# Second pass: the convolution matmuls split into 64×64 array tiles that skip structural zero weight blocks

A Trainium2 kernel in Tile, reviewed for correctness before it was run.

## The reference

~~~python
import numpy as np
import jax
import jax.numpy as jnp
def _softmax(x, axis=-1):
    return jax.nn.softmax(x, axis=axis)
def _gelu(x):
    return jax.nn.gelu(x, approximate=True)
def _silu(x):
    return jax.nn.silu(x)
def _sigmoid(x):
    return jax.nn.sigmoid(x)
def _layernorm(x, axis=-1, eps=1e-5):
    m = jnp.mean(x, axis=axis, keepdims=True)
    v = jnp.var(x, axis=axis, keepdims=True)
    return (x - m) / jnp.sqrt(v + eps)
def _scatter_add(tgt, idx, src, axis=0):
    return tgt.at[idx].add(src)
def _segment_sum(src, seg, n):
    return jax.ops.segment_sum(src, seg, n)
kernel_name = 'mk_conv_seq_d2_conv_nchw256_46142e'
def setup_inputs(seed: int = 0):
    np.random.seed(seed)
    _w = jnp.asarray
    def _rec_inputs():
        import jax
        import jax.numpy as jnp
        _gk = jax.random.key(seed)
        x = 7.22e-05 + 1 * jax.random.normal(jax.random.fold_in(_gk, 1), (8, 256, 64, 64), jnp.float32)
        return x
    x = _rec_inputs()
    def _L0_conv_setup():
        import jax, jax.numpy as jnp
        import numpy as np
        B, C, H, W = (8, 256, 64, 64)
        HEADS = 8
        R = 4
        EPS = 1e-06
        key = jax.random.key(seed)
        ks = jax.random.split(key, 6)
        s = lambda k, shape: jax.random.normal(k, shape, jnp.float32) * 0.02
        return {'x': jax.random.normal(ks[0], (B, C, H, W), jnp.float32), 'w_q': s(ks[1], (C, C)), 'w_kv': s(ks[2], (2 * C, C)), 'w_sr': s(ks[3], (C, C, R, R)), 'norm_g': jnp.ones((C,), jnp.float32), 'norm_b': jnp.zeros((C,), jnp.float32), 'w_out': s(ks[4], (C, C)), 'gamma_s': jnp.ones((1,), jnp.float32)}
    _L0_conv_all = _L0_conv_setup()
    _L0_conv_in = {k: v for k, v in _L0_conv_all.items() if k in ('w_q', 'w_kv', 'w_sr', 'norm_g', 'norm_b', 'w_out', 'gamma_s', )}
    del _L0_conv_all
    def _L1_conv_setup():
        import jax, jax.numpy as jnp
        import numpy as np
        DIM = 8
        ATT_EPS = 1e-15
        BN_EPS = 1e-06
        def _relu_linear_att(ms, H, W):
            B = ms.shape[0]
            d = DIM
            qkv = ms.reshape(B, -1, 3 * d, H * W).transpose(0, 1, 3, 2)
            q = jax.nn.relu(qkv[..., :d])
            k = jax.nn.relu(qkv[..., d:2 * d])
            v = qkv[..., 2 * d:]
            v = jnp.pad(v, ((0, 0), (0, 0), (0, 0), (0, 1)), constant_values=1.0)
            kv = jnp.einsum('bhnd,bhne->bhde', k, v)
            out = jnp.einsum('bhnd,bhde->bhne', q, kv)
            out = out[..., :-1] / (out[..., -1:] + ATT_EPS)
            return out.transpose(0, 1, 3, 2).reshape(B, -1, H, W)
        key = jax.random.key(seed)
        ks = jax.random.split(key, 6)
        B, C, H, W = (8, 256, 64, 64)
        td = 256
        return {'x': jax.random.normal(ks[0], (B, C, H, W), jnp.float32), 'w_qkv': jax.random.normal(ks[1], (3 * td, C), jnp.float32) * 0.05, 'w_dw': jax.random.normal(ks[2], (3 * td, 1, 5, 5), jnp.float32) * 0.05, 'w_pw': jax.random.normal(ks[3], (96, 8, 8), jnp.float32) * 0.05, 'w_proj': jax.random.normal(ks[4], (C, 2 * td), jnp.float32) * 0.05, 'bn_gamma': jnp.ones((C,), jnp.float32), 'bn_beta': jnp.zeros((C,), jnp.float32), 'bn_mean': jnp.zeros((C,), jnp.float32), 'bn_var': jnp.ones((C,), jnp.float32)}
    _L1_conv_all = _L1_conv_setup()
    _L1_conv_in = {k: v for k, v in _L1_conv_all.items() if k in ('w_qkv', 'w_dw', 'w_pw', 'w_proj', 'bn_gamma', 'bn_beta', 'bn_mean', 'bn_var', )}
    del _L1_conv_all
    return {
        "x": x,
        "L0_conv_w_q": _L0_conv_in["w_q"],
        "L0_conv_w_kv": _L0_conv_in["w_kv"],
        "L0_conv_w_sr": _L0_conv_in["w_sr"],
        "L0_conv_norm_g": _L0_conv_in["norm_g"],
        "L0_conv_norm_b": _L0_conv_in["norm_b"],
        "L0_conv_w_out": _L0_conv_in["w_out"],
        "L0_conv_gamma_s": _L0_conv_in["gamma_s"],
        "L1_conv_w_qkv": _L1_conv_in["w_qkv"],
        "L1_conv_w_dw": _L1_conv_in["w_dw"],
        "L1_conv_w_pw": _L1_conv_in["w_pw"],
        "L1_conv_w_proj": _L1_conv_in["w_proj"],
        "L1_conv_bn_gamma": _L1_conv_in["bn_gamma"],
        "L1_conv_bn_beta": _L1_conv_in["bn_beta"],
        "L1_conv_bn_mean": _L1_conv_in["bn_mean"],
        "L1_conv_bn_var": _L1_conv_in["bn_var"],
    }
def reference(x, L0_conv_w_q, L0_conv_w_kv, L0_conv_w_sr, L0_conv_norm_g, L0_conv_norm_b, L0_conv_w_out, L0_conv_gamma_s, L1_conv_w_qkv, L1_conv_w_dw, L1_conv_w_pw, L1_conv_w_proj, L1_conv_bn_gamma, L1_conv_bn_beta, L1_conv_bn_mean, L1_conv_bn_var):
    import jax
    import jax.numpy as jnp
    def _L0_conv_ref(x, w_q, w_kv, w_sr, norm_g, norm_b, w_out, gamma_s):
        import jax, jax.numpy as jnp
        import numpy as np
        B, C, H, W = (8, 256, 64, 64)
        HEADS = 8
        R = 4
        EPS = 1e-06
        up = x
        xr = jax.lax.conv_general_dilated(x, w_sr, window_strides=(R, R), padding='VALID', dimension_numbers=('NCHW', 'OIHW', 'NCHW'))
        mu = jnp.mean(xr, axis=1, keepdims=True)
        var = jnp.var(xr, axis=1, keepdims=True)
        xr = (xr - mu) / jnp.sqrt(var + EPS)
        xr = xr * norm_g[None, :, None, None] + norm_b[None, :, None, None]
        q = jnp.einsum('oc,bchw->bohw', w_q, up)
        kv = jnp.einsum('oc,bchw->bohw', w_kv, xr)
        k, v = jnp.split(kv, 2, axis=1)
        d = C // HEADS
        def to_tokens(t):
            b, c, hh, ww = t.shape
            return t.reshape(b, HEADS, d, hh * ww).transpose(0, 1, 3, 2)
        qh, kh, vh = (to_tokens(q), to_tokens(k), to_tokens(v))
        scale = d ** (-0.5)
        sim = jnp.einsum('bhid,bhjd->bhij', qh, kh) * scale
        attn = jax.nn.softmax(sim, axis=-1)
        out = jnp.einsum('bhij,bhjd->bhid', attn, vh)
        out = out.transpose(0, 1, 3, 2).reshape(B, C, H, W)
        out = jnp.einsum('oc,bchw->bohw', w_out, out)
        return up + gamma_s[0] * out
    def _L1_conv_ref(x, w_qkv, w_dw, w_pw, w_proj, bn_gamma, bn_beta, bn_mean, bn_var):
        import jax, jax.numpy as jnp
        import numpy as np
        DIM = 8
        ATT_EPS = 1e-15
        BN_EPS = 1e-06
        def _relu_linear_att(ms, H, W):
            B = ms.shape[0]
            d = DIM
            qkv = ms.reshape(B, -1, 3 * d, H * W).transpose(0, 1, 3, 2)
            q = jax.nn.relu(qkv[..., :d])
            k = jax.nn.relu(qkv[..., d:2 * d])
            v = qkv[..., 2 * d:]
            v = jnp.pad(v, ((0, 0), (0, 0), (0, 0), (0, 1)), constant_values=1.0)
            kv = jnp.einsum('bhnd,bhne->bhde', k, v)
            out = jnp.einsum('bhnd,bhde->bhne', q, kv)
            out = out[..., :-1] / (out[..., -1:] + ATT_EPS)
            return out.transpose(0, 1, 3, 2).reshape(B, -1, H, W)
        B, C, H, W = x.shape
        qkv = jnp.einsum('oc,bchw->bohw', w_qkv, x)
        dw = jax.lax.conv_general_dilated(qkv, w_dw, window_strides=(1, 1), padding=[(2, 2), (2, 2)], dimension_numbers=('NCHW', 'OIHW', 'NCHW'), feature_group_count=qkv.shape[1])
        G, O, I = w_pw.shape
        agg = jnp.einsum('goi,bgihw->bgohw', w_pw, dw.reshape(B, G, I, H, W)).reshape(B, G * O, H, W)
        ms = jnp.concatenate([qkv, agg], axis=1)
        att = _relu_linear_att(ms, H, W)
        p = jnp.einsum('oc,bchw->bohw', w_proj, att)
        inv = bn_gamma / jnp.sqrt(bn_var + BN_EPS)
        p = p * inv[None, :, None, None] + (bn_beta - bn_mean * inv)[None, :, None, None]
        return x + p
    def _gn(v, G=32, eps=1e-5):
        B_, C_, H_, W_ = v.shape
        g = v.reshape(B_, G, C_ // G, H_, W_)
        m = jnp.mean(g, axis=(2, 3, 4), keepdims=True)
        s = jnp.var(g, axis=(2, 3, 4), keepdims=True)
        return ((g - m) / jnp.sqrt(s + eps)).reshape(v.shape)
    def _ln_c(v, eps=1e-6):
        m = jnp.mean(v, axis=1, keepdims=True)
        s = jnp.var(v, axis=1, keepdims=True)
        return (v - m) / jnp.sqrt(s + eps)
    def _ln_t(v, eps=1e-5):
        m = jnp.mean(v, axis=-1, keepdims=True)
        s = jnp.var(v, axis=-1, keepdims=True)
        return (v - m) / jnp.sqrt(s + eps)
    def _to_tokens(v):
        B_, C_, H_, W_ = v.shape
        return v.reshape(B_, C_, H_ * W_).transpose(0, 2, 1)
    def _from_tokens(t, like):
        B_, C_, H_, W_ = like.shape
        return t.transpose(0, 2, 1).reshape(B_, C_, H_, W_)
    x = _L0_conv_ref(x, L0_conv_w_q, L0_conv_w_kv, L0_conv_w_sr, L0_conv_norm_g, L0_conv_norm_b, L0_conv_w_out, L0_conv_gamma_s)
    x = _L1_conv_ref(x, L1_conv_w_qkv, L1_conv_w_dw, L1_conv_w_pw, L1_conv_w_proj, L1_conv_bn_gamma, L1_conv_bn_beta, L1_conv_bn_mean, L1_conv_bn_var)
    return x
~~~

## The kernel before

This version passed the check below.

Parts that the change does not touch are left out, as marked.

~~~python
from contextlib import ExitStack
from types import SimpleNamespace
import concourse.bass as bass
import concourse.tile as tile
from concourse import mybir
from concourse._compat import with_exitstack
from concourse.masks import make_identity
F32 = mybir.dt.float32
AF = mybir.ActivationFunctionType
ALU = mybir.AluOpType
AX = mybir.AxisListType
P = 128
C = 256
HH = WW = 64
HW = HH * WW
R = 4
NB = HH // R
NK = NB * NB
HEADS = 8
D0 = C // HEADS
D1 = 8
NH = P // D1
KS = 5
QB = 512
NG = HW // QB
LN_EPS = 1e-6
BN_EPS = 1e-6
ATT_EPS = 1e-15
E_BUFS = 12
SUM_MAX = 1e17
INVERSE_MAX = 1e25
PW = WW + KS - 1
RS = 16
NS = HH // RS
BR = QB // WW
PE_TAPS = 6
# ... lines 37 to 53 left out
):
    nc = tc.nc
    B = x.shape[0]
    const = ctx.enter_context(tc.tile_pool(name="g_const", bufs=1))
    xpool = ctx.enter_context(tc.tile_pool(name="g_xpool", bufs=2))
    one = ctx.enter_context(tc.tile_pool(name="g_one", bufs=1))
    two = ctx.enter_context(tc.tile_pool(name="g_two", bufs=2))
    psum = ctx.enter_context(tc.tile_pool(name="g_psum", bufs=1, space=bass.MemoryType.PSUM))
    def bank(name):
        return psum.tile([P, 512], F32, tag="mm", name=name, bufs=4)
    def load_x(b):
        xt = xpool.tile([P, 2, HW], F32, tag="x", name=f"x_g")
# ... lines 66 to 70 left out
    def load(src, name):
        t = const.tile(list(src.shape), F32, tag=name, name=name)
        nc.sync.dma_start(t, src)
        return t
    wsr = const.tile([P, 2, R * R, C], F32, tag="wsr", name="wsr")
# ... lines 76 to 87 left out
    ident = const.tile([P, P], F32, tag="ident", name="ident")
    make_identity(nc, ident)
    mean_w = const.tile([P, P], F32, tag="mean_w", name="mean_w")
    nc.vector.memset(mean_w, 1.0 / C)
    mhalf = const.tile([P, 2], F32, tag="mhalf", name="mhalf")
    nc.vector.memset(mhalf, -0.5)
    wbd = const.tile([P, 6, P], F32, tag="wbd", name="wbd")
# ... lines 95 to 103 left out
    wtap = const.tile([P, 2, PE_TAPS, P], F32, tag="wtap", name="wtap")
# ... lines 105 to 107 left out
    bn = const.tile([P, 3, 2], F32, tag="bn", name="bn")
# ... lines 109 to 117 left out
    def keys_values(b, xt, kk, vv):
        taps_x = xt.rearrange("p c (i r j s) -> p c i r j s", r=R, s=R, j=WW // R)
        xr = two.tile([P, 2, NK], F32, tag="e", name=f"xr_g", bufs=4)
# ... lines 121 to 142 left out
        sq = two.tile([P, 2, NK], F32, tag="e", name=f"sq_g", bufs=4)
# ... lines 144 to 156 left out
        rstd = two.tile([P, 2, 2], F32, tag="rstd", name=f"rstd_g")
        nc.vector.tensor_scalar_add(rstd[:, 0], var[:, 0:2], LN_EPS)
        nc.gpsimd.tensor_tensor(rstd[:, 1], rstd[:, 0], mhalf, ALU.pow)
        wide = two.tile([P, 2, P], F32, tag="e", name=f"wide_g", bufs=4)
# ... lines 161 to 163 left out
        for kc in range(2):
            nc.tensor.matmul(rs[:, kc * P : (kc + 1) * P], wide[:, kc], ident, start=True, stop=True)
        yield
        for ci in range(2):
# ... lines 168 to 188 left out
    def layer0(b, xt):
        kk = one.tile([P, 2, NK], F32, tag="kk", name=f"kk_g")
        vv = one.tile([P, 2, C], F32, tag="vv", name=f"vv_g")
        yield from keys_values(b, xt, kk, vv)
        def queries(g, c):
# ... lines 194 to 202 left out
            qs = two.tile([P, QB], F32, tag="q", name=f"q_g_{g}_{c}")
            nc.scalar.mul(qs, ps, D0**-0.5)
            return qs
        def scores(w):
            g, c, h, bp = w["at"]
            rows = slice(h * D0, (h + 1) * D0)
            u = f"g_{g}_{c}_{h}_{bp}"
            sc = psum.tile([P, 2, NK], F32, tag="sc", name=f"sc_{u}", bufs=2)
            for j in range(2):
                blk = 2 * bp + j
                nc.tensor.matmul(
                    sc[:, j], w["q"][rows, blk * P : (blk + 1) * P], kk[rows, c], start=True, stop=True
                )
            nmax = two.tile([P, 2], F32, tag="nmax", name=f"nmax_{u}")
            nc.vector.tensor_reduce(nmax, sc, AX.X, ALU.max, negate=True)
            w["e"] = two.tile([P, 2, NK], F32, tag="e", name=f"e_{u}", bufs=4)
            for j in range(2):
# ... lines 220 to 226 left out
        def turned(w):
            u = "_".join(map(str, w["at"]))
            pt = bank(f"et_g_{u}").rearrange("p (k j n) -> p k j n", k=2, j=2)
            for kc in range(2):
                for j in range(2):
                    nc.tensor.transpose(pt[:, kc, j], w["e"][:, j, kc * P : (kc + 1) * P], ident)
            w["et"] = two.tile([P, 2, 2, P], F32, tag="et", name=f"et_g_{u}", bufs=3)
            nc.scalar.copy(w["et"], pt)
        def valued(w):
            g, c, h, bp = w["at"]
            if h == bp == 0:
                w["group"]["av"] = psum.tile([P, 4, 4, D0], F32, tag="av", name=f"av_g_{g}_{c}")
# ... lines 239 to 248 left out
        def normed(w):
            u = f"g_{w['at'][0]}_{w['at'][1]}"
            rsum = two.tile([P, 4, 4], F32, tag="rsum", name=f"rsum_{u}")
            nc.vector.reciprocal(rsum, w["sums"])
            tok = two.tile([P, 4, 4, D0], F32, tag="tok", name=f"tok_{u}", bufs=3)
# ... lines 254 to 257 left out
        def rows_again(g, c, tok):
# ... lines 259 to 263 left out
            a = two.tile([P, QB], F32, tag="att", name=f"att_g_{g}_{c}")
# ... lines 265 to 280 left out
        for n in range(len(order) + 6):
            if n < len(order):
                g, c, h, bp = order[n]
                if n % per == 0:
                    u = f"g_{g}_{c}"
                    sums = two.tile([P, 4, 4], F32, tag="sums", name=f"sums_{u}")
                    group = {}
                work[n] = {"at": order[n], "q": q[n // per], "sums": sums, "group": group}
                scores(work[n])
                if n % per == per - 3 and n + per < len(order):
                    q[n // per + 1] = queries(*order[n + per][:2])
            if 0 <= n - 1 < len(order):
                turned(work[n - 1])
            if 0 <= n - 2 < len(order):
                valued(work[n - 2])
                if (n - 2) % per == per - 1:
                    toks[(n - 2) // per] = normed(work[n - 2])
            if n >= 4 and (n - 4) % per == per - 1:
                i = (n - 4) // per
                att[i] = rows_again(i // 2, i % 2, toks.pop(i))
            if n >= 5 and (n - 5) % (2 * per) == 2 * per - 1:
                i = (n - 5) // (2 * per)
                added(i, [att.pop(2 * i), att.pop(2 * i + 1)])
            work.pop(n - 3, None)
            yield
    def qkv_strip(b, xt, chunk, s, made):
        u = f"g_{chunk}_{s}"
        st = two.tile([P, RS + 4, PW], F32, tag="strip", name=f"strip_{u}", bufs=4)
# ... lines 309 to 313 left out
        if s == NS - 1:
            nc.gpsimd.memset(st[:, RS + 2 :, 2 : PW - 2], 0.0)
        lo, hi = max(s * RS - 2, 0), min((s + 1) * RS + 2, HH)
        n_pieces = -(-(hi - lo) // BR)
        cuts = [lo + (hi - lo) * i // n_pieces for i in range(n_pieces + 1)]
        for r0, r1 in zip(cuts, cuts[1:]):
            ps = bank(f"qkv_{u}_{r0}")[:, : (r1 - r0) * WW]
            for ci in range(2):
# ... lines 322 to 327 left out
                )
            at = r0 - s * RS + 2
            nc.scalar.copy(
                st[:, at : at + r1 - r0, 2 : PW - 2], ps.rearrange("p (r w) -> p r w", w=WW)
            )
            yield
# ... lines 334 to 336 left out
    def depthwise(st, dw, chunk, which):
        for i, tap in enumerate(which):
            src, w = tap_view(st, tap, 0, RS), wdw[:, chunk, tap : tap + 1]
            if i == 0:
                nc.vector.tensor_scalar_mul(dw, src, w)
            else:
                nc.vector.scalar_tensor_tensor(dw, src, w, dw, ALU.mult, ALU.add)
            yield
    def inside(name, st, func):
        flat = two.tile([P, RS * WW], F32, tag="flat", name=name)
# ... lines 347 to 350 left out
    def kv_sums(b, t, s, strips, dws, sums, kvm):
        if s == 0:
            sums[t] = psum.tile([P, 2, C], F32, tag="kv", name=f"kv_g_{t}")
# ... lines 354 to 357 left out
        for i in range(n_tiles):
            u = f"g_{t}_{s}_{i}"
            pt = bank(f"kvt_{u}").rearrange("p (s k d) -> p s k d", s=2, k=2)
            for j in range(2):
                nc.tensor.transpose(pt[:, 0, j], flats[j][:, i * P : (i + 1) * P], ident)
                nc.tensor.matmul(
                    pt[:, 1, j],
                    dws[j].rearrange("p r w -> p (r w)")[:, i * P : (i + 1) * P],
                    wbd[:, 2 + 2 * j + t],
                    start=True,
                    stop=True,
                )
            kt = two.tile([P, 2, P], F32, tag="kt", name=f"kt_{u}")
            nc.scalar.activation(kt, pt[:, :, 0], AF.Relu)
            vt = two.tile([P, 2, P + 1], F32, tag="vt", name=f"vt_{u}")
# ... lines 373 to 375 left out
            for src in range(2):
                nc.tensor.matmul(
                    kv[:, src, : P + 1],
                    kt[:, src],
                    vt[:, src],
                    start=(s == 0 and i == 0 and src == 0),
                    stop=(s == NS - 1 and i == n_tiles - 1),
                    skip_group_check=True,
                )
        if s == NS - 1:
            for src in range(2):
                m = one.tile([P, P + NH], F32, tag=f"kvm{t}{src}", name=f"kvm_g_{t}_{src}")
# ... lines 388 to 391 left out
    def apply(b, s, xt, strips, dws, kvm):
        qs = {}
        for t in range(2):
            qs[t, 0] = inside(f"q0_g_{s}_{t}", strips[t], AF.Relu)
            qs[t, 1] = dws[t].rearrange("p r w -> p (r w)")
            for k in range(RS // BR):
                ps = bank(f"qa_g_{s}_{t}_{k}")
                cols = slice(k * QB, (k + 1) * QB)
                nc.tensor.matmul(ps, wbd[:, t], qs[t, 1][:, cols], start=True, stop=(PE_TAPS == 0))
                for i, tap in enumerate(pe_taps):
                    nc.tensor.matmul(
                        ps.rearrange("p (r w) -> p r w", w=WW),
                        wtap[:, t, i],
                        tap_view(strips[t], tap, k * BR, BR),
                        start=False,
                        stop=(i == PE_TAPS - 1),
                    )
                nc.scalar.activation(qs[t, 1][:, cols], ps, AF.Relu)
                yield
        for k in range(RS // BR):
            u = f"g_{s}_{k}"
            att = one.tile([P, 4, QB], F32, tag="att1", name=f"att1_{u}")
            tok = None
            for i in range(QB // P + 1):
                last, tok = tok, None
                if i < QB // P:
                    tok = two.tile([P, 2, 2, P], F32, tag="tok", name=f"tok1_{u}_{i}", bufs=3)
                    den = two.tile([P, 2, 2, 2, NH], F32, tag="den", name=f"den_{u}_{i}")
                    rows = slice(k * QB + i * P, k * QB + (i + 1) * P)
                    pns = []
                    for t in range(2):
                        pn = bank(f"n_{u}_{i}_{t}").rearrange("p (s n) -> p s n", s=2)
                        for src in range(2):
                            nc.tensor.matmul(
                                pn[:, src, : P + NH], qs[t, src][:, rows], kvm[t, src], start=True, stop=True
                            )
                        nc.vector.tensor_scalar_add(den[:, 0, t], pn[:, :, P : P + NH], ATT_EPS)
# ... lines 429 to 445 left out
            for oc in range(2):
# ... lines 447 to 451 left out
                y = two.tile([P, QB], F32, tag="y", name=f"y_{u}_{oc}")
# ... lines 453 to 458 left out
    def layer1(b, xt):
# ... lines 460 to 464 left out
        for n, (chunk, s, which) in enumerate(jobs):
            st = ready.pop()
            dw = two.tile([P, RS, WW], F32, tag="dw", name=f"dw_g_{chunk}_{s}", bufs=4)
            ahead = qkv_strip(b, xt, *jobs[n + 1][:2], ready) if n + 1 < len(jobs) else iter(())
            due = 0.0
            for i, _ in enumerate(depthwise(st, dw, chunk, which)):
                due += pace
                while due >= 1.0:
                    next(use, None)
                    due -= 1.0
                if i >= len(which) // 2 and i % 3 == 0:
                    next(ahead, None)
                yield
            steps(ahead)
            pair.append((st, dw))
            if len(pair) == 2:
# ... lines 481 to 483 left out
                if chunk >= 2:
                    use, pace = kv_sums(b, chunk % 2, s, strips, dws, sums, kvm), 0.5
                else:
                    use, pace = apply(b, s, xt, strips, dws, kvm), 0.5
            elif chunk >= 2:
# ... lines 489 to 499 left out
def first_pass(ctx: ExitStack, tc: tile.TileContext, a, fine, planes, x2d, kvd, wtd):
    nc = tc.nc
    B = a.x.shape[0]
    const = ctx.enter_context(tc.tile_pool(name="const", bufs=1))
    xpool = ctx.enter_context(tc.tile_pool(name="xpool", bufs=2))
    two = ctx.enter_context(tc.tile_pool(name="two", bufs=2))
    psum = ctx.enter_context(tc.tile_pool(name="psum", bufs=1, space=bass.MemoryType.PSUM))
    def bank(name):
        return psum.tile([P, 512], F32, tag="mm", name=name, bufs=5)
    def load(src, name):
        t = const.tile(list(src.shape), F32, tag=name, name=name)
# ... lines 511 to 513 left out
    def load_x(b):
        x_tiles[b] = xpool.tile([P, 2, HW], F32, tag="x", name=f"x_{b}")
# ... lines 516 to 528 left out
    ident = const.tile([P, P], F32, tag="ident", name="ident")
    make_identity(nc, ident)
    mean_w = const.tile([P, P], F32, tag="mean_w", name="mean_w")
    nc.vector.memset(mean_w, 1.0 / C)
    ones_w = const.tile([P, D0], F32, tag="ones_w", name="ones_w")
    nc.vector.memset(ones_w, 1.0)
    mhalf = const.tile([P, 2], F32, tag="mhalf", name="mhalf")
    nc.vector.memset(mhalf, -0.5)
    seen = const.tile([P, 4 * B * NG], F32, tag="seen", name="seen")
    vt = const.tile([P, 4, 2, 4, D0 + 1], F32, tag="vt", name="vt")
    nc.gpsimd.memset(vt[:, :, :, :, D0:], 1.0)
    kva = const.tile([P, 2, D0 + 1], F32, tag="kva", name="kva")
    def conv_weights():
        for j in (2, 4, 3, 5, 0, 1):
            n = 6 if j >= 2 else 4
            wd = two.tile([P, 16, 6, 16], F32, tag="wd", name=f"wd_{j}", bufs=1)
            nc.sync.dma_start(wd[:, :, :4], a.w_big[:, j].rearrange("p g (n f) -> p g n f", n=4))
            if n == 6:
                nc.vector.tensor_add(wd[:, :, 4:], wd[:, :, 0:4:2], wd[:, :, 1:4:2])
            for i in range(8):
                w = two.tile([P, 2, 6 * 16, D1], F32, tag="wb", name=f"wb_{j}_{i}", bufs=1)
# ... lines 550 to 559 left out
    def keys_values(b):
        xt = x_tiles[b]
        ln = lambda name: two.tile([P, 2, NK], F32, tag="ln", name=f"{name}_{b}", bufs=3)
        xr = ln("xr")
        ps = psum.tile([P, QB], F32, tag="sr", name=f"sr_{b}").rearrange("p (o k) -> p o k", o=2)
        taps = sorted((phase(dy, dx), dy * R + dx) for dy in range(R) for dx in range(R))
        for f, tap in taps:
            w = two.tile([P, 2, C], F32, tag="wsr", name=f"wsr_{b}_{f}", bufs=4)
            nc.sync.dma_start(w, a.w_sr[:, :, tap])
            for ci in range(2):
                for oc in range(2):
                    nc.tensor.matmul(
# ... lines 572 to 574 left out
                        start=(f == ci == oc == 0),
                        stop=(f == R * R - 1 and ci == 1),
                        skip_group_check=True,
                    )
            yield
# ... lines 580 to 599 left out
        rstd = two.tile([P, 2, 2], F32, tag="rstd", name=f"rstd_{b}")
# ... lines 601 to 606 left out
        for kc in range(2):
            nc.tensor.matmul(rs[:, kc * P : (kc + 1) * P], wide[:, kc, :P], ident, start=True, stop=True)
        for ci in range(2):
            nc.vector.tensor_mul(xr[:, ci], xr[:, ci], rs)
# ... lines 611 to 614 left out
        kk = two.tile([P, 2, NK], F32, tag="kk", name=f"kk_{b}")
        vv = two.tile([P, 2, C], F32, tag="vv", name=f"vv_{b}")
# ... lines 617 to 633 left out
    def queries(b, s, c):
# ... lines 635 to 643 left out
        qs = two.tile([P, QB], F32, tag="q", name=f"q_{b}_{s}_{c}")
        nc.scalar.copy(qs, ps)
        return qs
    def scores(b, s, c, kc, qs):
        scs = [bank(f"sc_{b}_{s}_{c}_{kc}_{h}") for h in range(4)]
        for h in range(4):
            rows = slice(h * D0, (h + 1) * D0)
            nc.tensor.matmul(
                scs[h], kks[b][rows, c, kc * P : (kc + 1) * P], qs[rows], start=True, stop=True
            )
        es = []
        for h in range(4):
            e = two.tile([P, QB], F32, tag="e", name=f"e_{b}_{s}_{c}_{kc}_{h}", bufs=E_BUFS)
# ... lines 657 to 660 left out
    def valued(b, s, c, kc, es):
        if kc == 0:
            sums["av"] = psum.tile([P, QB], F32, tag="av", name=f"av_{b}_{s}_{c}")
# ... lines 664 to 675 left out
    def counted(b, s, c, es):
        sums["den"] = psum.tile([P, QB], F32, tag="den", name=f"den_{b}_{s}_{c}")
        for h in range(4):
            nc.tensor.matmul(sums["den"][h * D0 : (h + 1) * D0], ones_w, es[h], start=True, stop=True)
    def normed(b, s, c):
        av, den = sums["av"], sums["den"]
        i = 2 * ((b * NG + s) * 2 + c)
        att = two.tile([P, QB], F32, tag="att", name=f"att_{b}_{s}_{c}", bufs=4)
        r = two.tile([P, QB], F32, tag="rden", name=f"rden_{b}_{s}_{c}")
# ... lines 685 to 699 left out
    def new_stage(b, s):
        st = two.tile([P, 6, 2, NB + 1, NB + 1], F32, tag="stage", name=f"stage_{b}_{s}")
        row, col = (0 if s // 4 else NB), (0 if s // 2 % 2 else NB)
        v = st.rearrange("p j f y x -> p (j f) y x")
        nc.gpsimd.memset(v[:, :, row], 0.0)
# ... lines 705 to 709 left out
    def qkv(b, s, st, j):
# ... lines 711 to 722 left out
        else:
            if j == 2:
                flats[b, s] = two.tile([P, 4, QB], F32, tag="flat", name=f"flat_{b}_{s}", bufs=1)
            flat = flats[b, s][:, j - 2]
            if j % 2:
                nc.vector.tensor_copy(flat, ps)
            else:
                nc.scalar.copy(flat, ps)
            nc.vector.tensor_copy(dst, flat.rearrange("p (f y x) -> p f y x", f=2, y=NB))
# ... lines 732 to 737 left out
    def turned(b, s, i):
# ... lines 739 to 741 left out
        if i == 0:
            kts[b, s] = two.tile([P, 4, 2, P], F32, tag="kt", name=f"kt_{b}_{s}", bufs=1)
        nc.scalar.activation(kts[b, s][:, i], pt[:, 0:2], AF.Relu)
        nc.vector.tensor_copy(vt[:, i, :, :, :D0], pt[:, 2:4].rearrange("p t (j d) -> p t j d", j=4))
    def summed(b, s):
        kt = kts.pop((b, s))
        kv = bank(f"kv_{b}_{s}")[:, : 2 * (D0 + 1)].rearrange("p (t e) -> p t e", t=2)
        for i in range(4):
            for t in range(2):
                for j in range(4):
                    cols = slice(j * D0, (j + 1) * D0)
                    nc.tensor.matmul(
# ... lines 754 to 757 left out
                        stop=(i == 3),
                        skip_group_check=True,
                    )
        if s == 0:
            nc.vector.tensor_copy(kva, kv)
        else:
            nc.vector.tensor_add(kva, kva, kv)
        if s == NG - 1:
            m = two.tile([P, 2, P + NH], F32, tag="kvm", name=f"kvm_{b}", bufs=1)
# ... lines 767 to 794 left out
    for n in range(n_all + 7):
        m = n - 1
        if n < n_all:
            b, s, c, kc = order[n]
            es[n] = scores(b, s, c, kc, q[n // 2])
        if 0 <= m < n_all:
            valued(*order[m], es[m])
            if order[m][3] == 1:
                counted(*order[m][:3], es.pop(m - 1))
                es.pop(m)
                att[order[m][:3]] = normed(*order[m][:3])
        if n < n_all and kc == 1:
            joined(es[n - 1], es[n])
        if n >= 10 and (n - 10) % 4 == 0:
            summed((n - 10) // 4 // NG, (n - 10) // 4 % NG)
        if n < n_all and kc == 0 and n + 2 < n_all:
            q.pop(n // 2 - 1, None)
            q[n // 2 + 1] = queries(*order[n + 2][:3])
        if n >= 6 and (n - 6) % 4 == 0 and (n - 6) // 4 < B * NG:
            fill += after((n - 6) // 4 // NG, (n - 6) // 4 % NG)
        next(weights, None)
        if n < n_all:
            b, at = n // 32, n % 32
            if b + 1 < B:
                if at == 10 and b > 0:
                    load_x(b + 1)
                if at == 12:
                    ahead = keys_values(b + 1)
                if 12 <= at < 20:
                    next(ahead)
                    next(ahead)
                elif at >= 20:
                    next(ahead, None)
        if fill:
            for f in fill.pop(0):
                f()
    for _ in weights:
        pass
    both = const.tile([P, 2], F32, tag="both", name="both")
    nc.vector.tensor_reduce(both, seen.rearrange("p (n k) -> p k n", k=2), AX.X, ALU.add)
    total = bank("total")[:, :2]
    nc.tensor.matmul(total, mean_w, both, start=True, stop=True)
    fits = const.tile([P, 4], F32, tag="fits", name="fits")
    nc.vector.tensor_scalar(fits[:, 0:1], total[:, 0:1], SUM_MAX / C, None, ALU.is_le)
    nc.vector.tensor_scalar(fits[:, 1:2], total[:, 1:2], INVERSE_MAX / C, None, ALU.is_le)
    nc.vector.tensor_mul(fits[:, 2:3], fits[:, 0:1], fits[:, 1:2])
    nc.vector.tensor_copy(fine, fits[:, 2:3])
def spread_sums(nc, m, msk, kva):
    for t in range(m.shape[1]):
        nc.vector.tensor_tensor(
            m[:, t, :P].rearrange("p (j e) -> p j e", e=D0),
            msk.rearrange("p (j e) -> p j e", e=D0),
            kva[:, t : t + 1, :D0].to_broadcast([P, 4, D0]),
            ALU.mult,
        )
        nc.vector.tensor_scalar_mul(m[:, t, P:], msk[:, ::D1], kva[:, t, D0:])
@with_exitstack
def second_pass(ctx: ExitStack, tc: tile.TileContext, a, planes, wtd, repd):
    nc = tc.nc
    B = a.x.shape[0]
    const = ctx.enter_context(tc.tile_pool(name="const2", bufs=1))
    two = ctx.enter_context(tc.tile_pool(name="two2", bufs=2))
    psum = ctx.enter_context(tc.tile_pool(name="psum2", bufs=1, space=bass.MemoryType.PSUM))
    def bank(name):
        return psum.tile([P, 512], F32, tag="mm", name=name, bufs=7)
    units = [(t, k, b) for t in range(2) for k in range(4) for b in range(B)]
    wt, data, cells = {}, {}, {}
    def load_weights(u, src):
        t, k, b = units[u]
        w = two.tile([P, 4, 6 * P], F32, tag="w", name=f"w_{t}_{k}_{src}", bufs=4)
        nc.sync.dma_start(w, wtd[2 + 2 * src + t][:, 4 * k : 4 * k + 4])
        wt[t, k, src] = w
    def load_data(u, src):
        t, k, b = units[u]
        d = two.tile([P, 4, (NB + 1) ** 2], F32, tag="d", name=f"d_{u}_{src}", bufs=6)
        nc.sync.dma_start(d, planes[b, 2 + 2 * src + t][4 * k : 4 * k + 4].rearrange("g p e -> p g e"))
        data[u, src] = d.rearrange("p g (y x) -> p g y x", x=NB + 1)
    def paired(u, src):
        d = data.pop((u, src))
        c = two.tile([P, 3, 4, (NB + 1) * NB // 2], F32, tag="c", name=f"c_{u}_{src}", bufs=3)
        v = c.rearrange("p n g (y x) -> p n g y x", x=NB // 2)
        d0, d1, d2 = (d[:, :, :, i : i + NB - 1 : 2] for i in range(3))
        nc.vector.tensor_sub(v[:, 0], d0, d1)
        nc.vector.tensor_sub(v[:, 1], d2, d1)
        nc.gpsimd.tensor_copy(v[:, 2], d1)
        cells[u, src] = c
    for src in range(2):
        load_weights(0, src)
        load_data(0, src)
    msk = const.tile([P, D0], F32, tag="msk", name="msk")
    nc.sync.dma_start(msk, a.mask4)
    rep_w = const.tile([P, P], F32, tag="rep_w", name="rep_w")
    nc.sync.dma_start(rep_w, a.replicate)
    vts = []
    for i in range(2):
        vts.append(const.tile([P, 2, 16, D0 + 1], F32, tag=f"vt{i}", name=f"vt{i}"))
        nc.gpsimd.memset(vts[i][:, :, :, D0:], 1.0)
    load_data(1, 0)
    load_data(1, 1)
    made, state = {}, {}
    def convolve(u, src):
        t, k, b = units[u]
        c, w = cells.pop((u, src)), wt[t, k, src]
        ps = [bank(f"cv_{u}_{src}_{i}") for i in range(3)]
        for g in range(4):
            for i in range(3):
                for da in range(2):
                    n = 2 * da + i if i < 2 else 4 + da
                    nc.tensor.matmul(
                        ps[i][:, g * P : (g + 1) * P],
                        c[:, i, g, da * (NB // 2) : da * (NB // 2) + P],
                        w[:, g, n * P : (n + 1) * P],
                        start=(da == 0),
                        stop=(da == 1),
                    )
        both = two.tile([P, QB], F32, tag="both", name=f"both_{u}_{src}")
        nc.scalar.copy(both, ps[2])
        if src == 0:
            made[u] = (two.tile([P, 2, 16, D0], F32, tag="kt", name=f"kt_{u}"), vts[u % 2])
        split = lambda ap: ap.rearrange("p (g f o) -> p g f o", g=4, f=16)
        for i in range(2):
            dst = made[u][src][:, i, :, :D0].rearrange("p f (g o) -> p g f o", g=4)
            if src == 0:
                s = two.tile([P, QB], F32, tag="s", name=f"s_{u}_{i}", bufs=3)
                nc.vector.tensor_add(s, ps[i], both)
                nc.scalar.activation(dst, split(s), AF.Relu)
            else:
                nc.vector.tensor_add(dst, split(ps[i]), split(both))
    def summed(u):
        kt, vt = made.pop(u)
        kv = psum.tile([P, QB], F32, tag="kv", name=f"kv_{u}")[:, : D0 + 1]
        for i in range(32):
            cols = slice(i % 4 * D0, (i % 4 + 1) * D0)
            nc.tensor.matmul(
                kv[cols], kt[:, i // 16, i % 16], vt[:, i // 16, i % 16], start=(i < 4), stop=(i >= 28)
            )
        m = two.tile([P, D0 + 4], F32, tag="m", name=f"m_{u}")
        nc.vector.tensor_mul(m[:, :D0], msk, kv[:, :D0])
        nc.vector.tensor_scalar_mul(m[:, D0:], msk[:, ::D1], kv[:, D0:])
        state["m"] = (u, m)
    def replicated():
        u, m = state.pop("m")
        t, k, b = units[u]
        ps = bank(f"rep_{u}")[:, : D0 + 4]
        nc.tensor.matmul(ps, rep_w, m, start=True, stop=True)
        r = two.tile([P, D0 + 4], F32, tag="rep", name=f"rep_{u}")
        nc.scalar.copy(r, ps)
        nc.sync.dma_start(repd[b, t][k], r)
    paired(0, 0)
    paired(0, 1)
    for u in range(len(units)):
        for src in range(2):
            convolve(u, src)
            if u + 2 < len(units):
                load_data(u + 2, src)
            if u + 1 < len(units):
                paired(u + 1, src)
            if units[u][2] == 4 and u + 8 < len(units):
                load_weights(u + 4, src)
            if u > 0:
                if src == 0:
                    summed(u - 1)
                else:
                    replicated()
    summed(len(units) - 1)
    replicated()
@with_exitstack
def third_pass(ctx: ExitStack, tc: tile.TileContext, a, planes, x2d, kvd, wtd, repd, out):
    nc = tc.nc
    B = a.x.shape[0]
    const = ctx.enter_context(tc.tile_pool(name="const3", bufs=1))
    two = ctx.enter_context(tc.tile_pool(name="two3", bufs=2))
    psum = ctx.enter_context(tc.tile_pool(name="psum3", bufs=1, space=bass.MemoryType.PSUM))
    def bank(name):
        return psum.tile([P, 512], F32, tag="mm", name=name, bufs=8)
    wt, data, reps, kvms = {}, {}, {}, {}
    units = [(b, half) for b in range(B) for half in range(2)]
    def load_data(u, i):
        b, half = units[u]
        t, k = i // 4, i % 4
        d = two.tile([P, 4, 9 * (NB + 1)], F32, tag="d", name=f"d_{b}_{half}_{t}_{k}", bufs=5)
        at = 8 * (NB + 1) * half
        nc.sync.dma_start(
            d, planes[b, t][4 * k : 4 * k + 4, :, at : at + 9 * (NB + 1)].rearrange("g p e -> p g e")
        )
        data[u, i] = d.rearrange("p g (y x) -> p g y x", x=NB + 1)
    def load_sums(b):
        kvms[b] = two.tile([P, 2, P + NH], F32, tag="kvm", name=f"kvm_{b}")
        nc.sync.dma_start(kvms[b], kvd[b])
        reps[b] = two.tile([P, 2, 4, D0 + 4], F32, tag="reps", name=f"reps_{b}")
        for t in range(2):
            nc.sync.dma_start(reps[b][:, t], repd[b, t].rearrange("k p n -> p k n"))
    for i in range(8):
        if i < 4:
            load_data(0, i)
        w = const.tile([P, 4, 512], F32, tag=f"w{i}", name=f"w{i}")
        nc.sync.dma_start(w, wtd[i // 4][:, 4 * (i % 4) : 4 * (i % 4) + 4])
        wt[i] = w
        if i == 0:
            load_sums(0)
            pix = const.tile([P, 16], F32, tag="pix", name="pix")
            nc.sync.dma_start(pix, a.pixel)
    vec = const.tile([P, 6, 2], F32, tag="vec", name="vec")
    nc.sync.dma_start(vec, a.vecs)
    wproj = const.tile([P, 4, C], F32, tag="wproj", name="wproj")
    nc.sync.dma_start(wproj, a.w_proj)
    ident = const.tile([P, P], F32, tag="ident", name="ident")
    make_identity(nc, ident)
    mhalf = const.tile([P, 2], F32, tag="mhalf", name="mhalf")
    nc.vector.memset(mhalf, -0.5)
    bn = const.tile([P, 3, 2], F32, tag="bn", name="bn")
    inv, shift = bn[:, 0], bn[:, 1]
    nc.vector.tensor_scalar_add(bn[:, 2], vec[:, 5], BN_EPS)
    nc.gpsimd.tensor_tensor(inv, bn[:, 2], mhalf, ALU.pow)
    nc.vector.tensor_mul(inv, inv, vec[:, 2])
    nc.vector.tensor_mul(shift, vec[:, 4], inv)
    nc.vector.tensor_sub(shift, vec[:, 3], shift)
    toks = {}
    def scaled(u):
        b, half = units[u]
        tok = two.tile([P, 16, 2, P], F32, tag="tok", name=f"tok_{b}_{half}")
        toks[u] = tok
        def convolved(i):
# ... lines 1018 to 1020 left out
            for g in range(4):
                for n in range(4):
                    da, db = n // 2, n % 2
                    nc.tensor.matmul(
                        ps[:, g * P : (g + 1) * P].rearrange("p (y x) -> p y x", x=NB),
                        wt[i][:, g, n * P : (n + 1) * P],
                        d[:, g, da : da + 8, db : db + NB],
                        start=(n == 0),
                        stop=(n == 3),
# ... lines 1030 to 1032 left out
            q = two.tile([P, 4, P], F32, tag="qg", name=f"qg_{b}_{half}_{i}", bufs=3)
            nc.scalar.activation(q, ps.rearrange("p (g n) -> p g n", g=4), AF.Relu)
            bd = two.tile([P, 4, P + 16], F32, tag="bd", name=f"bd_{b}_{half}_{i}", bufs=3)
# ... lines 1036 to 1052 left out
        def applied(i, q, bd):
            t, k = i // 4, i % 4
            den = two.tile([P, 2, 4, 16], F32, tag="deng", name=f"deng_{b}_{half}_{i}")
            pns = []
            for j in range(2):
                pn = bank(f"ng_{b}_{half}_{i}_{j}").rearrange("p (h n) -> p h n", h=2)
                for h in range(2):
                    nc.tensor.matmul(
                        pn[:, h, : P + 16], q[:, 2 * j + h], bd[:, 2 * j + h], start=True, stop=True
                    )
                nc.vector.tensor_scalar_add(den[:, 0, 2 * j : 2 * j + 2], pn[:, :, P : P + 16], ATT_EPS)
# ... lines 1064 to 1074 left out
        for i in range(8):
# ... lines 1076 to 1078 left out
            elif u + 1 < len(units):
                load_data(u + 1, i - 4)
            if last is not None:
                applied(i - 1, *last)
            last = now
# ... lines 1084 to 1086 left out
    def projected(u):
        b, half = units[u]
        kvm, tok = kvms[b], toks[u]
        at = 8 * (NB + 1) * half
        dst = out[b].rearrange("(c p) n -> p c n", p=P)
        y = two.tile([P, 2, HW // 2], F32, tag="y", name=f"y_{b}_{half}", bufs=1)
        yv = y.rearrange("p c (y a i x b j) -> p c a b i j y x", y=8, a=2, i=2, x=NB, b=2, j=2)
        def loads(cls):
            raw = two.tile([P, 2, 4, 8 * (NB + 1)], F32, tag="raw", name=f"raw_{b}_{half}_{cls}")
            lo = (NB + 1) * (cls // 2) + at
            for t in range(2):
                nc.sync.dma_start(
                    raw[:, t],
                    planes[b, t].rearrange("g (k i f) e -> g k i f e", k=4, i=D1)[
                        :, cls, :, :, lo : lo + 8 * (NB + 1)
                    ],
                )
            xs = two.tile([P, 2, 4, P], F32, tag="xs", name=f"xs_{b}_{half}_{cls}")
# ... lines 1105 to 1112 left out
        def flat(cls, raw):
            q = two.tile([P, 2, 4, P], F32, tag="q", name=f"q_{b}_{half}_{cls}")
# ... lines 1115 to 1123 left out
        def applied(cls, f, q):
            u = f"{b}_{half}_{cls}_{f}"
            den = two.tile([P, 2, 2, NH], F32, tag="den", name=f"den_{u}")
            pn = bank(f"n_{u}").rearrange("p (t n) -> p t n", t=2)
            for t in range(2):
                nc.tensor.matmul(pn[:, t, : P + NH], q[:, t, f], kvm[:, t], start=True, stop=True)
            nc.vector.tensor_scalar_add(den[:, 0], pn[:, :, P : P + NH], ATT_EPS)
            nc.vector.reciprocal(den[:, 1], den[:, 0])
            tr = two.tile([P, 2, P], F32, tag="tokr", name=f"tokr_{u}", bufs=3)
# ... lines 1133 to 1145 left out
        def proj(cls, att, xs, oc):
# ... lines 1147 to 1156 left out
            z = two.tile([P, 4, P], F32, tag="z", name=f"z_{u}")
# ... lines 1158 to 1177 left out
        for cls in range(4):
            att = two.tile([P, 4, 4, P], F32, tag="att", name=f"att_{b}_{half}_{cls}")
            for f in range(4):
                tr = applied(cls, f, flats[cls])
                yield
                if jobs:
                    jobs.pop(0)()
                    yield
                if last is not None:
                    turned(*last)
                    yield
                last = (cls, f, tr, att)
                if f == 0 and cls > 0:
                    p, xs = cls - 1, got.pop(cls - 1)[1]
                    jobs = [lambda p=p, xs=xs, att=was, oc=oc: proj(p, att, xs, oc) for oc in range(2)]
                if f == 1 and cls < 3:
                    got[cls + 1] = loads(cls + 1)
                if f == 2 and cls < 3:
                    flats[cls + 1] = flat(cls + 1, got[cls + 1][0])
            was = att
# ... lines 1198 to 1222 left out
def kernel_body(ctx: ExitStack, tc: tile.TileContext, a, out):
    nc = tc.nc
    B = a.x.shape[0]
    flag = ctx.enter_context(tc.tile_pool(name="flag", bufs=1))
    fine = flag.tile([P, 1], mybir.dt.int32, tag="fine", name="fine")
    dram = ctx.enter_context(tc.tile_pool(name="dram", bufs=1, space=bass.MemoryType.DRAM))
    def scratch(name, shape):
        return dram.tile(shape, F32, tag=name, name=name)
# ... lines 1231 to 1233 left out
    repd = {(b, t): scratch(f"rep_{b}_{t}", [4, P, D0 + 4]) for b in range(B) for t in range(2)}
    wtd = [scratch(f"wt_{j}", [P, 16, (4 if j < 2 else 6) * P]) for j in range(6)]
    first_pass(tc, a, fine, planes, x2d, kvd, wtd)
    second_pass(tc, a, planes, wtd, repd)
# ... lines 1238 to 1244 left out
def _conv(np, w_dw):
    w = np.zeros((4, D1, 4, 6, NH, 4, R * R), np.float32)
    w_dw = w_dw.reshape(6, NH, D1, KS, KS)
    def place(big, small, d):
        return 4 * d + (small if big else 2 + small)
    for k in range(4):
        for f in range(4):
            for n in range(4):
                for dy in range(R):
                    for dx in range(R):
                        ty = place(k // 2, f // 2, n // 2) - dy
                        tx = place(k % 2, f % 2, n % 2) - dx
                        if 0 <= ty < KS and 0 <= tx < KS:
                            w[k, :, f, :, :, n, phase(dy, dx)] = w_dw[:, :, :, ty, tx].transpose(2, 0, 1)
    return w.reshape(P, 6, NH, 4 * R * R)
def _layout(np, a):
# ... lines 1261 to 1278 left out
    return {
# ... lines 1280 to 1294 left out
        "mask4": np.tile(np.kron(np.eye(4, dtype=np.float32), np.ones((D1, D1), np.float32)), (4, 1)),
        "replicate": np.tile(np.eye(D1, dtype=np.float32), (NH, R * R)),
        "pixel": np.kron(np.eye(R * R, dtype=np.float32), np.ones((D1, 1), np.float32)),
    }
def build(arrays, out_shape):
    import concourse.bacc as _bacc
    nc = _bacc.Bacc("TRN2", target_bir_lowering=False, num_devices=1, dynamic_dma_scratch_size=1024)
    args = {
        n: nc.dram_tensor(f"in_{n}_dram", a.shape, mybir.dt.from_np(a.dtype), kind="ExternalInput").ap()
        for n, a in arrays.items()
    }
    out = nc.dram_tensor("out_0_dram", out_shape, F32, kind="ExternalOutput").ap()
# ... lines 1307 to 1317 left out
~~~

## The change

The composed depthwise and pointwise weights are zero in one 64-row by 64-column block for each vertical offset `da`. The change cuts each 128×128 matmul into row halves `r` and output halves `m`, and streams only 64 columns where the other half of the weights is zero. The accumulator index `i` rotates with `slot + r`, so that neighbouring row tiles write different PSUM banks. Each bank is started once and then accumulates over all four groups `g`.

~~~diff
--- before.py
+++ after.py
@@ -896,18 +896,25 @@
         t, k, b = units[u]
         c, w = cells.pop((u, src)), wt[t, k, src]
         ps = [bank(f"cv_{u}_{src}_{i}") for i in range(3)]
         for g in range(4):
-            for i in range(3):
-                for da in range(2):
-                    n = 2 * da + i if i < 2 else 4 + da
-                    nc.tensor.matmul(
-                        ps[i][:, g * P : (g + 1) * P],
-                        c[:, i, g, da * (NB // 2) : da * (NB // 2) + P],
-                        w[:, g, n * P : (n + 1) * P],
-                        start=(da == 0),
-                        stop=(da == 1),
-                    )
+            for slot in range(3):
+                for whole in (True, False):
+                    for r in range(2):
+                        i, da = (slot + r) % 3, r if whole else 1 - r
+                        n = 2 * da + i if i < 2 else 4 + da
+                        lo, width = (0, P) if whole else (64 * da, 64)
+                        first = whole and g == 0 and r == (1 if i == 1 else 0)
+                        for m in range(2):
+                            at = da * (NB // 2) + 64 * m
+                            nc.tensor.matmul(
+                                ps[i][64 * m : 64 * m + 64, g * P + lo : g * P + lo + width],
+                                c[64 * r : 64 * r + 64, i, g, at : at + 64],
+                                w[64 * r : 64 * r + 64, g, n * P + lo : n * P + lo + width],
+                                start=first,
+                                stop=(g == 3 and not whole),
+                                skip_group_check=True,
+                            )
         both = two.tile([P, QB], F32, tag="both", name=f"both_{u}_{src}")
         nc.scalar.copy(both, ps[2])
         if src == 0:
             made[u] = (two.tile([P, 2, 16, D0], F32, tag="kt", name=f"kt_{u}"), vts[u % 2])
~~~

## The check

The check is the build for the chip, then a run in the instruction-level simulator with its race detector on. The run must end, and the outputs must be finite and agree with the reference within bounds. The ways it can end:

A. it passes
B. a data race: two accesses to the same memory (SBUF, PSUM or DRAM) that nothing orders, a PSUM bank conflict among them
C. a semaphore race: a wait that different increments can meet, or an increment or clear that is not ordered with a wait and can change what the wait sees
D. deadlock or hang: instructions wait on each other for ever, whether the build finds the cycle, the simulator stops, or the run times out
E. NaN or inf turns up in an output or on the way
F. wrong values: finite, but they differ from the reference by more than the check allows
G. a read of memory that was never written or still holds another tile's data, or an access out of bounds
H. the build refuses the kernel: no space, an operand or instruction that the hardware rules do not allow, or a check of the builder such as low-precision accumulation
I. the chip stops the program with an error

## The review, before the run

**Zero blocks.** `place` gives input row `4*d + (small if big else 2+small)`, and a tap exists only for `0 <= ty < 5`.
- Rows 0–63 have `k//2 == 0`. With `da=0` the positions are 2 and 3, which reach every `dy`. With `da=1` they are 6 and 7, which reach only `dy` 2 and 3.
- Rows 64–127 have `k//2 == 1`. With `da=0` the positions are 0 and 1, which reach only `dy` 0 and 1. With `da=1` they are 4 and 5, which reach every `dy`.

Columns are phase-major (`split` uses `f=16`, then `o`). The `s//4` padding in `new_stage` shows that phases 0–7 are `dy < 2`. So `lo = 64 * da` keeps the right half, and `wd[:, :, 4:]` sums the two `db` weights of one `da`, which keeps the same zeros. Safe.

**Coverage.** Every `i` meets all four `(r, da)` pairs, since `r=0` comes at `slot=i` and `r=1` at `slot=(i-1)%3`. Safe.

**Shapes.** `at + 64` is at most 8+64+64 = 136, the size of `c`. Operands start at partition 0 or 64, and the output half starts at `64*m`. Both operands share the row half. Safe.

**Start flags: the place that deserves the least trust.** There is now one start per bank and output half, under `whole and g == 0 and r == (1 if i == 1 else 0)`. Issue order at `g=0`:
- slot 0: `r=0` → bank 0 (start); `r=1` → bank 1 (start); then the two narrow matmuls on the same banks.
- slot 1: `r=0` → bank 1; `r=1` → `i = (1+1)%3 = 2`, which is **the first write to `ps[2]`, with `start=False`**; then the narrow ones, again with `r=1` on bank 2.
- slot 2: `r=0` → `i=2`, **start=True**; `r=1` → bank 0.

Banks 0 and 1 are started by their first write. Bank 2 is not. Its two `r=1` contributions for `g=0` (all columns with `da=1`, columns 0–63 with `da=0`) are issued first. The start then clears the written bits and overwrites columns 0–127. As the Trainium skill's PSUM page states, a first matmul of a group clears the bits of its bank and written quadrants and overwrites its outputs, so the earlier partial sum is gone. The flag would have to select `r=1` for `i=2` as well.

**What is lost.** `ps[2]` holds `d1·(w0+w1)`, copied to `both` and added to both other accumulators. For `g=0` half the contraction rows are missing. Groups 1 to 3 are right: their bits are clear after that late start, so each first write overwrites. The error hits 4 of the 16 groups for each `t`, image and `src`, so keys and values are both wrong. It goes through `summed` and `repd` into the third pass.

**Stale data.** The early `start=False` writes may add to what an earlier tile left in that bank. The late start overwrites exactly those columns, so nothing stale survives. A simulator that counts an accumulation as a read could refuse there. `skip_group_check=True` removes the group check that might have complained.

**Size of the error.** The aggregated branch adds roughly 1e-4 to 1e-3 to an output of order 1. A loose bound could hide the error, but the float32 path suggests a bound tighter than that.

**Row tiles on one bank.** At each slot boundary `r=1` on bank `slot+1` is followed by `r=0` on the same bank. The rotation separates only neighbours inside a slot. On silicon, different row tiles in one bank can collide.

**Slots.** `mm` has 7 buffers plus one `kv` bank, which makes 8. Three are live per `convolve`, and one is used by `replicated`. Unchanged, and Tile orders the readers and writers. No explicit semaphores are touched.

**Stop flags.** Columns of groups 0–2 never see `stop=True`; the flag has no effect on the data.

Chances: A 0.12, B 0.07, C 0.01, D 0.01, E 0.04, F 0.56, G 0.16, H 0.02, I 0.01.
Forecast: F.

## The result

The version read memory that it had not written, or went out of bounds.

~~~text
RuntimeError: Attempt to read data for psum tensor cv_0_0_2_16690 (id: 2308) accessed memory that's potentially conflicting with
  - kv_7_7_16598 (line 508, id: 2304)
~~~

## The repair

A later version passed the same check. Against the failing version:

~~~diff
--- before.py
+++ after.py
@@ -850,19 +850,19 @@
         nc.vector.tensor_scalar_mul(m[:, t, P:], msk[:, ::D1], kva[:, t, D0:])
 @with_exitstack
 def second_pass(ctx: ExitStack, tc: tile.TileContext, a, planes, wtd, repd):
     nc = tc.nc
     B = a.x.shape[0]
     const = ctx.enter_context(tc.tile_pool(name="const2", bufs=1))
     two = ctx.enter_context(tc.tile_pool(name="two2", bufs=2))
     psum = ctx.enter_context(tc.tile_pool(name="psum2", bufs=1, space=bass.MemoryType.PSUM))
     def bank(name):
-        return psum.tile([P, 512], F32, tag="mm", name=name, bufs=7)
+        return psum.tile([P, 512], F32, tag="mm", name=name, bufs=6)
     units = [(t, k, b) for t in range(2) for k in range(4) for b in range(B)]
     wt, data, cells = {}, {}, {}
     def load_weights(u, src):
         t, k, b = units[u]
         w = two.tile([P, 4, 6 * P], F32, tag="w", name=f"w_{t}_{k}_{src}", bufs=4)
         nc.sync.dma_start(w, wtd[2 + 2 * src + t][:, 4 * k : 4 * k + 4])
         wt[t, k, src] = w
     def load_data(u, src):
         t, k, b = units[u]
@@ -885,92 +885,113 @@
     nc.sync.dma_start(msk, a.mask4)
     rep_w = const.tile([P, P], F32, tag="rep_w", name="rep_w")
     nc.sync.dma_start(rep_w, a.replicate)
     vts = []
     for i in range(2):
         vts.append(const.tile([P, 2, 16, D0 + 1], F32, tag=f"vt{i}", name=f"vt{i}"))
         nc.gpsimd.memset(vts[i][:, :, :, D0:], 1.0)
     load_data(1, 0)
     load_data(1, 1)
-    made, state = {}, {}
-    def convolve(u, src):
+    made = {}
+    def convolve(u):
         t, k, b = units[u]
-        c, w = cells.pop((u, src)), wt[t, k, src]
-        ps = [bank(f"cv_{u}_{src}_{i}") for i in range(3)]
-        for g in range(4):
-            for slot in range(3):
+        c = [cells.pop((u, src)) for src in range(2)]
+        banks = {}
+        for step in range(6):
+            now = []
+            for r in range(2):
+                src, i = (step // 3 + r) % 2, 2 - step % 3
+                if step < 3:
+                    banks[src, i] = bank(f"cv_{u}_{src}_{i}")
+                now.append((r, src, i))
+            for g in range(4):
                 for whole in (True, False):
-                    for r in range(2):
-                        i, da = (slot + r) % 3, r if whole else 1 - r
+                    for r, src, i in now:
+                        da = r if whole else 1 - r
                         n = 2 * da + i if i < 2 else 4 + da
                         lo, width = (0, P) if whole else (64 * da, 64)
-                        first = whole and g == 0 and r == (1 if i == 1 else 0)
                         for m in range(2):
                             at = da * (NB // 2) + 64 * m
                             nc.tensor.matmul(
-                                ps[i][64 * m : 64 * m + 64, g * P + lo : g * P + lo + width],
-                                c[64 * r : 64 * r + 64, i, g, at : at + 64],
-                                w[64 * r : 64 * r + 64, g, n * P + lo : n * P + lo + width],
-                                start=first,
-                                stop=(g == 3 and not whole),
+                                banks[src, i][64 * m : 64 * m + 64, g * P + lo : g * P + lo + width],
+                                c[src][64 * r : 64 * r + 64, i, g, at : at + 64],
+                                wt[t, k, src][64 * r : 64 * r + 64, g, n * P + lo : n * P + lo + width],
+                                start=(step < 3 and g == 0 and whole),
+                                stop=(step >= 3 and g == 3 and not whole),
                                 skip_group_check=True,
                             )
-        both = two.tile([P, QB], F32, tag="both", name=f"both_{u}_{src}")
-        nc.scalar.copy(both, ps[2])
-        if src == 0:
-            made[u] = (two.tile([P, 2, 16, D0], F32, tag="kt", name=f"kt_{u}"), vts[u % 2])
+            if step < 3:
+                for r, src, i in now:
+                    mark = two.tile([P, 2], F32, tag="mark", name=f"mark_{u}_{src}_{i}")
+                    at = 64 * (1 - r)
+                    nc.scalar.copy(mark, banks[src, i][:, at : at + 3 * P + 1 : 3 * P])
+            yield
+        kt = two.tile([P, 2, 16, D0], F32, tag="kt", name=f"kt_{u}")
+        made[u] = (kt, vts[u % 2])
         split = lambda ap: ap.rearrange("p (g f o) -> p g f o", g=4, f=16)
-        for i in range(2):
-            dst = made[u][src][:, i, :, :D0].rearrange("p f (g o) -> p g f o", g=4)
-            if src == 0:
-                s = two.tile([P, QB], F32, tag="s", name=f"s_{u}_{i}", bufs=3)
-                nc.vector.tensor_add(s, ps[i], both)
-                nc.scalar.activation(dst, split(s), AF.Relu)
-            else:
-                nc.vector.tensor_add(dst, split(ps[i]), split(both))
+        both = []
+        for src in range(2):
+            both.append(two.tile([P, QB], F32, tag="both", name=f"both_{u}_{src}", bufs=4))
+            nc.scalar.copy(both[src], banks[src, 2])
+        for i in (1, 0):
+            for src in range(2):
+                dst = made[u][src][:, i, :, :D0].rearrange("p f (g o) -> p g f o", g=4)
+                if src == 0:
+                    s = two.tile([P, QB], F32, tag="s", name=f"s_{u}_{i}", bufs=3)
+                    nc.vector.tensor_add(s, banks[src, i], both[src])
+                    nc.scalar.activation(dst, split(s), AF.Relu)
+                else:
+                    nc.vector.tensor_add(dst, split(banks[src, i]), split(both[src]))
+        yield
     def summed(u):
         kt, vt = made.pop(u)
-        kv = psum.tile([P, QB], F32, tag="kv", name=f"kv_{u}")[:, : D0 + 1]
+        kv = psum.tile([P, QB], F32, tag="kv", name=f"kv_{u}", bufs=2)[:, : D0 + 1]
         for i in range(32):
             cols = slice(i % 4 * D0, (i % 4 + 1) * D0)
             nc.tensor.matmul(
                 kv[cols], kt[:, i // 16, i % 16], vt[:, i // 16, i % 16], start=(i < 4), stop=(i >= 28)
             )
         m = two.tile([P, D0 + 4], F32, tag="m", name=f"m_{u}")
         nc.vector.tensor_mul(m[:, :D0], msk, kv[:, :D0])
         nc.vector.tensor_scalar_mul(m[:, D0:], msk[:, ::D1], kv[:, D0:])
-        state["m"] = (u, m)
-    def replicated():
-        u, m = state.pop("m")
+        return m
+    def replicated(u, m):
         t, k, b = units[u]
-        ps = bank(f"rep_{u}")[:, : D0 + 4]
-        nc.tensor.matmul(ps, rep_w, m, start=True, stop=True)
+        ps = psum.tile([P, QB], F32, tag="kv", name=f"rep_{u}", bufs=2)[:, : D0 + 4]
+        for j in range(4):
+            cols = slice(j * D0, (j + 1) * D0)
+            nc.tensor.matmul(ps[cols], rep_w[:, cols], m, start=True, stop=True)
         r = two.tile([P, D0 + 4], F32, tag="rep", name=f"rep_{u}")
         nc.scalar.copy(r, ps)
         nc.sync.dma_start(repd[b, t][k], r)
     paired(0, 0)
     paired(0, 1)
-    for u in range(len(units)):
-        for src in range(2):
-            convolve(u, src)
-            if u + 2 < len(units):
-                load_data(u + 2, src)
-            if u + 1 < len(units):
-                paired(u + 1, src)
-            if units[u][2] == 4 and u + 8 < len(units):
-                load_weights(u + 4, src)
-            if u > 0:
-                if src == 0:
-                    summed(u - 1)
-                else:
-                    replicated()
-    summed(len(units) - 1)
-    replicated()
+    sums = {}
+    for u in range(len(units) + 2):
+        if u < len(units):
+            for src in range(2):
+                if u + 2 < len(units):
+                    load_data(u + 2, src)
+                if units[u][2] == 4 and u + 8 < len(units):
+                    load_weights(u + 4, src)
+            steps = convolve(u)
+            for step in range(3):
+                next(steps)
+        if u > 1:
+            replicated(u - 2, sums.pop(u - 2))
+        if 0 < u <= len(units):
+            sums[u - 1] = summed(u - 1)
+        if u < len(units):
+            for _ in steps:
+                pass
+            for src in range(2):
+                if u + 1 < len(units):
+                    paired(u + 1, src)
 @with_exitstack
 def third_pass(ctx: ExitStack, tc: tile.TileContext, a, planes, x2d, kvd, wtd, repd, out):
     nc = tc.nc
     B = a.x.shape[0]
     const = ctx.enter_context(tc.tile_pool(name="const3", bufs=1))
     two = ctx.enter_context(tc.tile_pool(name="two3", bufs=2))
     psum = ctx.enter_context(tc.tile_pool(name="psum3", bufs=1, space=bass.MemoryType.PSUM))
     def bank(name):
         return psum.tile([P, 512], F32, tag="mm", name=name, bufs=8)
~~~

## Which parts matter

Each of these was run through the same check:

- only the part of the repair at lines 859 to 859 (from `return psum.tile([P, 512], F32, tag="mm", name=name, bufs=7)`) of the failing version: read memory that it had not written, or went out of bounds, as before
- the repair without its part at lines 859 to 859 (from `return psum.tile([P, 512], F32, tag="mm", name=name, bufs=7)`) of the failing version: was refused by the build ("ValueError: Not enough space for pool "psum2" with 18 kb per partition, max_allocated=0 in MemoryType.PSUM. There was 8 banks left /   Pool allocated at kernel.py:857 /   line 1342, in kernel: nc = build(arrays, arrays["x"].shape)")

## Why

**The fault.** Two lines of the change disagree about which row half reaches an accumulator first:

- `i, da = (slot + r) % 3, r if whole else 1 - r`
- `first = whole and g == 0 and r == (1 if i == 1 else 0)`

The order at `g == 0`, with two `m` halves for each entry:

- Slot 0, whole: `r=0` opens `ps[0]` with `start=True`, and `r=1` opens `ps[1]` with `start=True`. The narrow matmuls follow on the same two banks. That is eight matmuls.
- Slot 1, whole: `r=0` adds two matmuls to `ps[1]`. Then `r=1` gives `i = (1+1)%3 = 2`. For `i == 2` the flag wants `r == 0`, so this is `start=False`.
- Slot 2, whole: `r=0` gives `i = 2` and `start=True`, too late.

The eleventh matmul in the code order of `convolve(0, 0)` is therefore the first access to `cv_0_0_2`, and it accumulates. Accumulation reads what is in the bank wherever the written bits are set. `second_pass` opens its PSUM pool after `first_pass`, and the bytes were last held by `kv_7_7`, which is the first pass's `bank(f"kv_{b}_{s}")` with `b=7, s=7`. The access covers columns 0–127. `kv_7_7` used 2·(32+1) = 66 columns from column 0. The tool reports this as an "Attempt to read data for psum tensor" `cv_0_0_2_16690` in conflict with `kv_7_7_16598`. The names match the trace. The message gives no instruction number; the count above supplies the place.

A second harm lies behind the first. The late `start=True` in slot 2 would discard the `r=1` contributions already made to `ps[2]` for `g == 0`. The run stopped before any values could show it.

**What the repair does about it.** The curing logic is `start=(step < 3 and g == 0 and whole)`, together with `if step < 3:` opening each bank in the step that first writes it. Steps 0–2 visit each of the six `(src, i)` pairs once. Steps 3–5 return with `src` swapped and never start. Within a visit the first matmuls are `g == 0`, `whole`, for both `m`, so each bank's first write on each partition half has `start=True`. Later groups in the same bank still use `start=False` on columns not yet written, and the repair passes, so that idiom was not the trouble. This is a real cure: it removes the stale read and the late clear together.

**What has nothing to do with it.** Changing `bufs=7` to `bufs=6` alone failed as before. Leaving only that line out was refused: 7 `mm` banks plus the two `kv` buffers make 9 banks of 2 KiB, the 18 kb in the message, against 8 banks. The line makes room for `kv` with `bufs=2` and is not part of the cure. Nothing in the trace ties the new `replicated` column blocks, the moved `paired` and `load_weights` calls, or the later `replicated(u - 2, ...)` to this message. They were not run separately.

The `mark` copies read each bank between its two row-half visits, and no line shown reads `mark` afterwards. Their visible effect is to place a reader between the two row tiles' writes. They address a different risk.

**Smallest repair (not run).** Keep the failing version and write `first = whole and g == 0 and r == (0 if i == 0 else 1)`. First visits are then `ps[0]` by `r=0`, and `ps[1]` and `ps[2]` by `r=1`, each started once on each partition half.

**Not settled.** No run shows whether that one line is enough, or whether the check would next object to the two row tiles sharing a bank without a reader between them. That line also leaves the neighbouring row tiles at each slot boundary, which can collide on a chip.

## On a chip

The fault would harm a chip too. By the Trainium skill's PSUM page, a matmul without the first flag adds onto old data where the written bits are set, and a later first-flag matmul clears the bits and overwrites with no error, so by the code's order `ps[2]` would silently lose half its contraction rows for `g == 0`. The row tiles are a separate chip risk: the same page records that two TensorE writes from different row tiles into one bank and quadrant at the same time raise a collision error, and the rotation leaves such neighbours at each slot boundary. No chip run is shown.

## The review in hindsight

The review named the cause exactly: "**the first write to `ps[2]`, with `start=False`**", followed by the `start=True` in slot 2. It then chose F instead of G.

The step that went wrong is under stale data: "The late start overwrites exactly those columns, so nothing stale survives." That judges the early access by what remains at the end. A check on reads objects at the access itself, and it comes first. The review saw this: "A simulator that counts an accumulation as a read could refuse there." It left the point at 0.16.

The code gave enough to order the two events. The bad access is the eleventh matmul of the very first `convolve` call. It goes into a pool opened after `first_pass` had used the same PSUM, so the bank holds another tile's bytes. Wrong values could appear only after the third pass had written outputs. The estimate of the error's size was a guess and did not bear on which event came first.

The row-tile remark was sound as a chip risk. The repair's `mark` copies put a reader at exactly that place.

## What to carry to other kernels

When a change reorders or rotates the matmuls of an accumulation group, list the first write to each bank on each 32-partition quadrant in issue order, and check that this one carries `start=True` and that no later one does while a sum in that bank and quadrant is still open. A matmul with `start=False` accumulates wherever the written bit is still set, so as the first write to a bank it can read an earlier tile's bytes even if a later start overwrites them. When one fault has both an early bad access and a late wrong value, expect the simulator to report the access first. Recount the banks whenever a PSUM tag gains buffers: here 7 + 2 exceeded 8 and the build refused it.
